# A change to a kernel

A Trainium2 kernel in Tile for eight cores. Each change is traced through the code before it is run; then its result is given, and at the end why.

## The inputs

From the reference program:

~~~python
kernel_name = 'mk_prb_d1_jaxref_r4_e89807'
_drawn_inputs = setup_float32
def setup_float32(seed: int=0):
    np.random.seed(seed)
    _w = jnp.asarray
    def _L0_attn_setup():
        import jax, jax.numpy as jnp
        import numpy as np
        B, T, D, H, R = (1, 1024, 256, 16, 64)
        HD = D // H
        STD = 0.02
        def _low_rank_proj(x, a, b):
            mid = jnp.einsum('btd,hdr->bhtr', x, a)
            return jnp.einsum('bhtr,hrd->bhtd', mid, b)
        key = jax.random.key(0)
        ks = jax.random.split(key, 8)
        return {'hidden_states': jax.random.normal(ks[0], (B, T, D), jnp.float32), 'q_a': STD * jax.random.normal(ks[1], (H, D, R), jnp.float32), 'q_b': STD * jax.random.normal(ks[2], (H, R, HD), jnp.float32), 'k_a': STD * jax.random.normal(ks[3], (H, D, R), jnp.float32), 'k_b': STD * jax.random.normal(ks[4], (H, R, HD), jnp.float32), 'v_w': STD * jax.random.normal(ks[5], (D, D), jnp.float32), 'v_b': jnp.zeros((D,), jnp.float32), 'o_w': STD * jax.random.normal(ks[6], (D, D), jnp.float32), 'o_b': jnp.zeros((D,), jnp.float32)}
    _L0_attn_in = _L0_attn_setup()
    def _L0_ffn_setup():
        import jax, jax.numpy as jnp
        import numpy as np
        N_EXPERT_CAPACITY = 2
        key = jax.random.key(0)
        k1, k2, k3, k4 = jax.random.split(key, 4)
        B, S, D, E, F = (8, 256, 256, 8, 512)
        x = jax.random.normal(k1, (B, S, D), dtype=jnp.float32)
        choice_w = jax.random.uniform(k2, (E, D), dtype=jnp.float32, minval=-1.0, maxval=1.0) * (1.0 / np.sqrt(D))
        w1 = jax.random.uniform(k3, (E, D, F), dtype=jnp.float32, minval=-1.0, maxval=1.0) * (1.0 / np.sqrt(D))
        w2 = jax.random.uniform(k4, (E, F, D), dtype=jnp.float32, minval=-1.0, maxval=1.0) * (1.0 / np.sqrt(F))
        return {'x': x, 'choice_w': choice_w, 'w1': w1, 'w2': w2}
    _L0_ffn_in = _L0_ffn_setup()
    _d = {'L0_attn_hidden_states': _L0_attn_in['hidden_states'], 'L0_attn_q_a': _L0_attn_in['q_a'], 'L0_attn_q_b': _L0_attn_in['q_b'], 'L0_attn_k_a': _L0_attn_in['k_a'], 'L0_attn_k_b': _L0_attn_in['k_b'], 'L0_attn_v_w': _L0_attn_in['v_w'], 'L0_attn_v_b': _L0_attn_in['v_b'], 'L0_attn_o_w': _L0_attn_in['o_w'], 'L0_attn_o_b': _L0_attn_in['o_b'], 'L0_ffn_choice_w': _L0_ffn_in['choice_w'], 'L0_ffn_w1': _L0_ffn_in['w1'], 'L0_ffn_w2': _L0_ffn_in['w2']}
    _x0 = _d['L0_attn_hidden_states']
    _d['L0_attn_hidden_states'] = jax.random.normal(jax.random.fold_in(jax.random.key(0), 1), (16, 512, 256), dtype=_x0.dtype)
    del _x0
    return _d
def setup_float32(seed=0):
    import zlib
    import numpy as np
    out = dict(_drawn_inputs(seed))
    spreads = {'L0_attn_v_b': (0.0, 0.292), 'L0_attn_o_b': (0.0, 0.1)}
    factors = {'L0_attn_q_a': 8.0,
     'L0_attn_q_b': 8.0,
     'L0_attn_k_a': 8.0,
     'L0_attn_k_b': 8.0,
     'L0_attn_v_w': 4.8}
    for name, (base, spread) in spreads.items():
        noise = np.random.default_rng([zlib.crc32(name.encode()), seed]).standard_normal(out[name].shape)
        drawn = base * np.exp(spread * noise) if base else spread * noise
        out[name] = jnp.asarray(drawn.astype(out[name].dtype))
    for name, factor in factors.items():
        out[name] = (out[name] * factor).astype(out[name].dtype)
    return out
def setup_inputs():
    return {k: jnp.asarray(v).astype(jnp.bfloat16) for k, v in setup_float32(0).items()}
~~~

## The kernel

This version passes the check below.

~~~python
from itertools import chain
import concourse.bass as bass
import concourse.tile as tile
from concourse import mybir
from concourse.masks import make_identity
F32 = mybir.dt.float32
BF = mybir.dt.bfloat16
I32 = mybir.dt.int32
ACT = mybir.ActivationFunctionType
ALU = mybir.AluOpType
AX = mybir.AxisListType
CORES = ("core_a", "core_b", "hbm")
SHIFT = 26.0
def input_shard_spec():
    return {"L0_attn_hidden_states": (CORES, None, None)}
def kernel(tc, ins, outs):
    nc = tc.nc
    V, A, G, PE, SY = nc.vector, nc.scalar, nc.gpsimd, nc.tensor, nc.sync
    x = ins["L0_attn_hidden_states"]
    out = outs[0]
    NB = 2
    with (
        tc.sbuf_pool(name="cst", bufs=1) as cst,
        tc.sbuf_pool(name="wrk", bufs=2) as wrk,
        tc.sbuf_pool(name="ptp", bufs=20) as ptp,
        tc.psum_pool(name="psc", bufs=2) as psc,
        tc.psum_pool(name="psm", bufs=2) as psm,
        tc.psum_pool(name="psy", bufs=1) as psy,
        tc.tile_pool(name="drm", bufs=1, space=bass.MemoryType.DRAM) as drm,
    ):
        def sb(shape, dt, name):
            return cst.tile(shape, dt, name=name)
        early_cm = tc.sbuf_pool(name="early", bufs=1)
        early = early_cm.__enter__()
        def eb(shape, dt, name):
            return early.tile(shape, dt, name=name)
        def mps(shape, dt, name="mps"):
            return psm.tile(shape, dt, name=name, tag="mps")
        x_sb = sb([128, 8, 256], BF, "x_sb")
        qa = eb([128, 32, 64], BF, "qa")
        ka = eb([128, 32, 64], BF, "ka")
        qb = eb([128, 16, 16], BF, "qb")
        kb = eb([128, 16, 16], BF, "kb")
        vw = eb([128, 2, 256], BF, "vw")
        ow = sb([128, 2, 256], BF, "ow")
        cw = eb([8, 256], BF, "cw")
        vb = sb([128, 2], BF, "vb")
        ob = sb([128, 256], BF, "ob")
        w1 = sb([128, 8, 2, 512], BF, "w1")
        w2 = sb([128, 8, 4, 256], BF, "w2")
        xv = x[:, :, :].rearrange("b (t p) d -> p (b t) d", p=128)
        kav = ins["L0_attn_k_a"][:, :, :].flatten().rearrange("(p j r) -> p j r", p=128, j=32)
        qav = ins["L0_attn_q_a"][:, :, :].flatten().rearrange("(p j r) -> p j r", p=128, j=32)
        SY.dma_start(out=x_sb[:, 0:4], in_=xv[:, 0:4])
        SY.dma_start(out=ka[0:64], in_=kav[0:64])
        SY.dma_start(out=qa[0:64], in_=qav[0:64])
        SY.dma_start(out=x_sb[:, 4:8], in_=xv[:, 4:8])
        for (t_, n_) in ((kb, "L0_attn_k_b"), (qb, "L0_attn_q_b")):
            src = ins[n_][:, :, :].rearrange("h r e -> r h e")
            for hh in range(2):
                SY.dma_start(out=t_[64 * hh : 64 * hh + 64], in_=src)
        SY.dma_start(out=cw[:], in_=ins["L0_ffn_choice_w"][:, :])
        SY.dma_start(out=ka[64:128], in_=kav[64:128])
        SY.dma_start(out=qa[64:128], in_=qav[64:128])
        SY.dma_start(out=vw[:], in_=ins["L0_attn_v_w"][:, :].rearrange("(a p) i -> p a i", p=128))
        SY.dma_start(out=ow[:], in_=ins["L0_attn_o_w"][:, :].rearrange("(a p) i -> p a i", p=128))
        with nc.allow_non_contiguous_dma(reason="512-byte bias vector"):
            SY.dma_start(out=vb[:], in_=ins["L0_attn_v_b"][:].rearrange("(a p) -> p a", p=128))
        SY.dma_start(out=ob[:], in_=ins["L0_attn_o_b"][:].partition_broadcast(128))
        for e in range(8):
            SY.dma_start(out=w1[:, e], in_=ins["L0_ffn_w1"][e].rearrange("(p h) f -> p h f", h=2))
        SY.dma_start(out=w2[:, 0:4], in_=ins["L0_ffn_w2"][0:4].rearrange("e (a p) d -> p e a d", p=128))
        SY.dma_start(out=w2[:, 4:8], in_=ins["L0_ffn_w2"][4:8].rearrange("e (a p) d -> p e a d", p=128))
        ident = sb([128, 128], BF, "ident")
        make_identity(nc, ident[:])
        ip_i = sb([128, 1], I32, "ip_i")
        G.iota(ip_i[:], pattern=[[0, 1]], base=0, channel_multiplier=1)
        tmp_i = sb([128, 1], I32, "tmp_i")
        maskO = sb([128, 1], F32, "maskO")
        maskE = sb([128, 1], F32, "maskE")
        shb = sb([128, 1], F32, "shb")
        G.memset(shb[:], -SHIFT)
        warm = sb([128, 1], F32, "warm")
        A.activation(warm[:], shb[:], ACT.Exp)
        vpad = sb([128, NB * 4, 16, 32], BF, "vpad")
        V.memset(vpad[:], 0.0)
        identf = sb([128, 128], F32, "identf")
        make_identity(nc, identf[:])
        ones = sb([128, 128], BF, "ones")
        G.memset(ones[:], 1.0)
        onespad = sb([128, 4, 32], BF, "onespad")
        G.memset(onespad[:], 0.0)
        for i in range(4):
            G.memset(onespad[:, i, 8 * i : 8 * i + 8], 1.0)
        iota_p = sb([128, 1], F32, "iota_p")
        row_i = eb([128, 128], I32, "row_i")
        G.iota(row_i[:], pattern=[[1, 128]], base=1, channel_multiplier=0)
        iota_row = sb([128, 128], BF, "iota_row")
        tmp_i2 = sb([128, 1], I32, "tmp_i2")
        c1 = sb([128, 1], F32, "c1")
        bd_i = eb([128, 128], I32, "bd_i")
        G.iota(bd_i[:], pattern=[[1, 128]], base=128, channel_multiplier=-1)
        bd_i2 = eb([128, 128], I32, "bd_i2")
        bd = sb([128, 128], BF, "bd")
        st = sb([128, 8, 6], F32, "st")
        mv = sb([128, 8, 2], F32, "mv")
        rstd = sb([128, 8], F32, "rstd")
        xn = sb([128, 8, 256], BF, "xn")
        va = sb([128, 8], F32, "va")
        si = sb([128, 8], I32, "si")
        sq = sb([128, 8], F32, "sq")
        def stats(i):
            V.bn_stats(st[:, i], x_sb[:, i])
            V.bn_aggr(mv[:, i], st[:, i])
        def newton(b):
            bs = slice(4 * b, 4 * b + 4)
            V.tensor_scalar(va[:, bs], mv[:, bs, 1], 1e-5, None, ALU.add)
            yield
            V.tensor_scalar(si[:, bs], va[:, bs].bitcast(I32), 1, None, ALU.logical_shift_right)
            yield
            V.tensor_scalar(rstd[:, bs].bitcast(I32), si[:, bs], -1.0, float(0x5F3759DF), ALU.mult, ALU.add)
            yield
            for _ in range(3):
                V.tensor_tensor(sq[:, bs], rstd[:, bs], rstd[:, bs], ALU.mult)
                yield
                V.scalar_tensor_tensor(sq[:, bs], sq[:, bs], -0.5, va[:, bs], ALU.mult, ALU.mult)
                yield
                V.scalar_tensor_tensor(rstd[:, bs], sq[:, bs], 1.5, rstd[:, bs], ALU.add, ALU.mult)
                yield
        def dsl(ap2, H):
            return ap2.rearrange("p (m h) -> p h m", h=2)[:, H]
        xT = eb([128, 2, 1024], BF, "xT")
        xnT = sb([128, 2, 1024], BF, "xnT")
        def xpose(src, dst, b, e0, e1):
            tp = mps([128, 2, 512], BF)
            for i in range(4):
                for H in range(2):
                    PE.transpose(tp[:, H, 128 * i : 128 * i + 128], dsl(src[:, b * 4 + i], H), ident[:])
            sl = slice(512 * b, 512 * b + 512)
            if e0 is e1 is A:
                A.copy(dst[:, :, sl], tp[:])
            else:
                for H, e in enumerate((e0, e1)):
                    if e is A:
                        A.copy(dst[:, H, sl], tp[:, H])
                    else:
                        V.tensor_copy(dst[:, H, sl], tp[:, H])
        WT = {}
        aTs = {}
        def w_xpose(nm, g):
            a_ = ka if nm == "k" else qa
            ps = slice(64 * g, 64 * g + 64)
            tp = psc.tile([128, 16, 64], BF, name="tp", tag="sc")
            aT = eb([128, 64, 16], BF, f"aT{nm}{g}")
            for jh in range(2):
                for jj in range(8 * jh, 8 * jh + 8):
                    PE.transpose(tp[:, jj], a_[ps, 2 * jj : 2 * jj + 2, :].rearrange("p a r -> p (a r)"), ident[ps, ps])
                A.copy(aT[:, :, 8 * jh : 8 * jh + 8], tp[:, 8 * jh : 8 * jh + 8].rearrange("p j d -> p d j"))
            aTs[nm, g] = aT
        def w_fold(nm, g, tags, eng):
            b_ = kb if nm == "k" else qb
            aT = aTs[nm, g]
            for H in range(2):
                wp = psy.tile([128, 128], F32, name="wp", tag=tags[H]) if tags else mps([128, 128], F32)
                for h in range(8):
                    PE.matmul(
                        wp[:, 16 * h : 16 * h + 16],
                        lhsT=aT[64 * H : 64 * H + 64, 8 * h : 8 * h + 8, :].rearrange("r d j -> r (d j)"),
                        rhs=b_[64 * H : 64 * H + 64, 8 * g + h, :],
                        start=True, stop=True,
                    )
                w_ = sb([128, 128], BF, f"W{nm}{g}{H}")
                if eng is A:
                    A.copy(w_[:], wp[:])
                else:
                    V.tensor_copy(w_[:], wp[:])
                WT[nm, g, H] = w_
        qT = sb([128, 2, 1024], BF, "qT")
        kE = sb([128, 2, 1024], BF, "kE")
        kO = sb([128, 2, 1024], BF, "kO")
        def proj_qk(b, g, qeng=None):
            for nm in ("k", "q"):
                pp = mps([128, 512], F32)
                for H in range(2):
                    PE.matmul(pp[:], lhsT=WT[nm, g, H][:], rhs=xnT[:, H, 512 * b : 512 * b + 512], start=(H == 0), stop=(H == 1))
                sl = slice(512 * b, 512 * b + 512)
                if nm == "q":
                    if qeng is A:
                        A.copy(qT[:, g, sl], pp[:])
                    else:
                        V.tensor_copy(qT[:, g, sl], pp[:])
                else:
                    kt = wrk.tile([128, 512], BF, name="kt")
                    A.copy(kt[:], pp[:])
                    V.tensor_scalar(kE[:, g, sl], kt[:], maskE[:], None, ALU.mult)
                    V.tensor_scalar(kO[:, g, sl], kt[:], maskO[:], None, ALU.mult)
        vT = sb([128, 2, 256], BF, "vT")
        def proj_v(b):
            for s2 in range(2):
                pp = mps([128, 2, 256], F32)
                for s in range(2):
                    t = b * 4 + s2 * 2 + s
                    for H in range(2):
                        PE.matmul(pp[:, s], lhsT=xnT[:, H, 128 * t : 128 * t + 128], rhs=vT[:, H], start=(H == 0), stop=(H == 1))
                t0 = b * 4 + s2 * 2
                src = pp[:].rearrange("p s (hp par e) -> p (s hp) par e", par=2, e=16)
                dst = vpad[:, t0 : t0 + 2].rearrange("p s (hp par) w -> p (s hp) (par w)", par=2)
                for par in range(2):
                    V.tensor_copy(dst[:, :, par * 48 : par * 48 + 16], src[:, :, par])
        lps = mps
        cwT = sb([128, 2, 8], BF, "cwT")
        sew = sb([128, 8], F32, "sew")
        with tc.manual_schedule(engines={mybir.EngineType.PE, mybir.EngineType.Activation, mybir.EngineType.DVE}):
            for i in range(4):
                stats(i)
            xpose(x_sb, xT, 0, A, A)
            w_xpose("k", 0)
            n0 = newton(0)
            for _ in range(3):
                next(n0)
            V.tensor_scalar(tmp_i[:], ip_i[:], 16, None, ALU.bitwise_and)
            next(n0)
            V.tensor_scalar(maskO[:], tmp_i[:], 16.0, None, ALU.is_equal)
            next(n0)
            V.tensor_scalar(maskE[:], tmp_i[:], 0.0, None, ALU.is_equal)
            next(n0)
            V.tensor_scalar(tmp_i2[:], ip_i[:], 4, None, ALU.logical_shift_right)
            next(n0)
            V.tensor_scalar(c1[:], tmp_i2[:], 1.0, None, ALU.add)
            next(n0)
            V.tensor_scalar(bd_i2[:], bd_i[:], 15, None, ALU.bitwise_and)
            next(n0)
            V.tensor_scalar(bd[:], bd_i2[:], 0.0, None, ALU.is_equal)
            for _ in n0:
                pass
            w_xpose("q", 0)
            w_fold("k", 0, "YL", A)
            for i in range(4):
                V.tensor_scalar(xn[:, i], x_sb[:, i], mv[:, i, 0:1], rstd[:, i : i + 1], ALU.subtract, ALU.mult)
            xpose(x_sb, xT, 1, A, A)
            w_fold("q", 0, "YL", A)
            stats(4)
            stats(5)
            xpose(xn, xnT, 0, A, V)
            stats(6)
            stats(7)
            tpc = lps([128, 2, 8], BF)
            for H in range(2):
                PE.transpose(tpc[:, H], dsl(cw[:], H), ident[0:8, 0:8])
            V.tensor_copy(cwT[:], tpc[:])
            proj_qk(0, 0, A)
            rp = lps([128, 9, 8], F32)
            for H in range(2):
                PE.matmul(rp[:, 8], lhsT=ones[:], rhs=cwT[:, H], start=(H == 0), stop=(H == 1))
            for i in range(8):
                for H in range(2):
                    PE.matmul(rp[:, i], lhsT=xT[:, H, 128 * i : 128 * i + 128], rhs=cwT[:, H], start=(H == 0), stop=(H == 1))
            for _ in newton(1):
                pass
        yu = sb([128, 2, NB, 512], BF, "yu")
        yT = sb([128, 2, NB, 512], BF, "yT")
        pts = {}
        Ls = {}
        us = {}
        late_cm = tc.sbuf_pool(name="late", bufs=1, reuse_waits="tile")
        def lb(shape, dt, name):
            return late.tile(shape, dt, name=name)
        units = [(b, g, qd, kind) for b in range(NB) for g in range(2) for qd in range(2) for kind in range(5)]
        def score(i):
            b, g, qd, kind = units[i]
            rr = (2 * qd, 2 * qd + 1)
            u = psc.tile([128, 2, 512], F32, name="u", tag="sc")
            pt = ptp.tile([128, 2, 512], BF, name="pt")
            us[i] = u, pt
            if kind < 2:
                items = [(0, kind, 0)]
            elif kind < 4:
                items = [(0, kind - 2, 1), (384, kind - 2, 3)]
            else:
                items = [(0, 0, 2), (256, 1, 2)]
            for c0, par, j in items:
                kk = kE if par == 0 else kO
                n = 512 - 128 * j
                for bank in range(2):
                    r = rr[bank]
                    PE.matmul(
                        u[:, bank, c0 : c0 + n],
                        lhsT=kk[32 * r : 32 * r + 32, g, 512 * b + 128 * j : 512 * b + 128 * j + 128],
                        rhs=qT[32 * r : 32 * r + 32, g, 512 * b + 128 * j : 512 * b + 512],
                        start=True, stop=True, skip_group_check=True,
                    )
                    pts[b, g, r, par, j] = (pt, bank, c0)
        def expo(i):
            u, pt = us.pop(i)
            kind = units[i][3]
            A.activation(pt[:], u[:], ACT.Exp, bias=shb[:], scale=0.25)
            if kind < 2:
                aps = [(pt[:, :, 0:128], [[0, 2], [1, 128]])]
            elif kind < 4:
                aps = [(pt[:, :, 0:128], [[0, 2], [1, 128]]), (pt[:, :, 384:512], [[0, 2], [1, 128]])]
            else:
                blk = pt[:].rearrange("p a (c t) -> p a c t", c=2)[:, :, :, 0:128]
                aps = [(blk, [[0, 2], [0, 2], [1, 128]])]
            for blk, pat in aps:
                G.affine_select(out=blk, in_=blk, pattern=pat, compare_op=ALU.is_ge, fill=0.0, base=0, channel_multiplier=-1)
        def av(b, g):
            if g == 0:
                Ls[b] = psy.tile([128, 512], F32, name="L", tag="L")
            L = Ls[b]
            Y = psy.tile([128, 512], F32, name="Y", tag="Y")
            for j in range(4):
                for par in range(2):
                    for dst, isL in ((Y, 0), (L, 1)):
                        for r in range(4):
                            pt, bank, c0 = pts[b, g, r, par, j]
                            n = 512 - 128 * j
                            h = g * 8 + 2 * r + par
                            first = j == 0 and par == 0 and (not isL or g == 0)
                            last = j == 3 and par == 1 and (not isL or g == 1)
                            PE.matmul(
                                dst[32 * r : 32 * r + 32, 128 * j : 512],
                                lhsT=onespad[:, 2 * g + par] if isL else vpad[:, b * 4 + j, h],
                                rhs=pt[:, bank, c0 : c0 + n],
                                start=first, stop=last, skip_group_check=True,
                            )
                    if (j, par) != (3, 1):
                        yield
            V.tensor_copy(yu[:, g, b], Y[:])
            yield
        def norm(b):
            L = Ls[b]
            Lsb = wrk.tile([128, 512], F32, name="Lsb")
            A.copy(Lsb[:], L[:])
            yield
            ltp = mps([128, 4, 128], F32)
            for t in range(4):
                PE.transpose(ltp[:, t], Lsb[:, 128 * t : 128 * t + 128], identf[:])
            rl = wrk.tile([128, 4, 16], F32, name="rl")
            V.reciprocal(rl[:], ltp[:].rearrange("p t (c k) -> p t c k", k=8)[:, :, :, 0])
            rlb = wrk.tile([128, 4, 2, 4, 2, 16], BF, name="rlb")
            for t in range(4):
                for g in range(2):
                    V.tensor_copy(
                        rlb[:, t, g],
                        rl[:, t].rearrange("p (r g c) -> p g r c", r=4, g=2)[:, g][:, :, :, None].to_broadcast([128, 4, 2, 16]),
                    )
            yield
            yield
            for g in range(2):
                R = mps([128, 512], F32)
                for t in range(4):
                    PE.matmul(R[:, 128 * t : 128 * t + 128], lhsT=rlb[:, t, g].rearrange("p r c e -> p (r c e)"), rhs=ident[:], start=True, stop=True)
                V.tensor_tensor(yT[:, g, b], yu[:, g, b], R[:], ALU.mult)
                yield
        def g_vT():
            tpv = mps([128, 4, 128], BF)
            for H in range(2):
                for a in range(2):
                    PE.transpose(tpv[:, H * 2 + a], dsl(vw[:, a], H), ident[:])
            yield
            V.tensor_copy(vT[:].rearrange("p h (a o) -> p (h a) o", a=2), tpv[:])
        def g_w(nm):
            a_, b_ = (ka, kb) if nm == "k" else (qa, qb)
            ps = slice(64, 128)
            tp = mps([128, 16, 64], BF)
            aT = eb([128, 64, 16], BF, f"aT{nm}1")
            for jh in range(2):
                for jj in range(8 * jh, 8 * jh + 8):
                    PE.transpose(tp[:, jj], a_[ps, 2 * jj : 2 * jj + 2, :].rearrange("p a r -> p (a r)"), ident[ps, ps])
                yield
                A.copy(aT[:, :, 8 * jh : 8 * jh + 8], tp[:, 8 * jh : 8 * jh + 8].rearrange("p j d -> p d j"))
            yield
            aTs[nm, 1] = aT
            w_fold(nm, 1, None, V)
            yield
        def g_proj_v(b):
            for s2 in range(2):
                pp = mps([128, 2, 256], F32)
                for s in range(2):
                    t = b * 4 + s2 * 2 + s
                    for H in range(2):
                        PE.matmul(pp[:, s], lhsT=xnT[:, H, 128 * t : 128 * t + 128], rhs=vT[:, H], start=(H == 0), stop=(H == 1))
                t0 = b * 4 + s2 * 2
                src = pp[:].rearrange("p s (hp par e) -> p (s hp) par e", par=2, e=16)
                dst = vpad[:, t0 : t0 + 2].rearrange("p s (hp par) w -> p (s hp) (par w)", par=2)
                for par in range(2):
                    V.tensor_copy(dst[:, :, par * 48 : par * 48 + 16], src[:, :, par])
                yield
        def g_proj_qk(b, g):
            sl = slice(512 * b, 512 * b + 512)
            for nm in ("k", "q"):
                pp = mps([128, 512], F32)
                for H in range(2):
                    PE.matmul(pp[:], lhsT=WT[nm, g, H][:], rhs=xnT[:, H, sl], start=(H == 0), stop=(H == 1))
                yield
                if nm == "q":
                    V.tensor_copy(qT[:, g, sl], pp[:])
                else:
                    kt = wrk.tile([128, 512], BF, name="kt")
                    A.copy(kt[:], pp[:])
                    V.tensor_scalar(kE[:, g, sl], kt[:], maskE[:], None, ALU.mult)
                    V.tensor_scalar(kO[:, g, sl], kt[:], maskO[:], None, ALU.mult)
        def g_xnT1():
            tp = mps([128, 2, 512], BF)
            for i in range(4):
                for H in range(2):
                    PE.transpose(tp[:, H, 128 * i : 128 * i + 128], dsl(xn[:, 4 + i], H), ident[:])
            yield
            A.copy(xnT[:, 0, 512:1024], tp[:, 0])
            V.tensor_copy(xnT[:, 1, 512:1024], tp[:, 1])
        lg = eb([128, 8, 8], F32, "lg")
        t1 = eb([128, 8, 8], F32, "t1")
        m8 = sb([128, 8], F32, "m8")
        s8 = sb([128, 8], F32, "s8")
        prob = eb([128, 8, 8], F32, "prob")
        probh = sb([128, 8, 8], BF, "probh")
        prep = eb([128, 4, 8, 2, 8], F32, "prep")
        VV = eb([128, 512], F32, "VV")
        lo = sb([128, 1], F32, "lo")
        thr = sb([128, 1], F32, "thr")
        base = sb([128, 1], F32, "base")
        cnt = sb([128, 1], F32, "cnt")
        ind = sb([128, 1], BF, "ind")
        junk = eb([128, 512], BF, "junk")
        msk = eb([128, 512], F32, "msk")
        cum = eb([128, 512], F32, "cum")
        zer = eb([128, 512], BF, "zer")
        pos = eb([128, 512], BF, "pos")
        posT = sb([128, 4, 16], BF, "posT")
        posd = drm.tile([16, 512], BF, name="posd")
        def g_router():
            V.tensor_copy(sew[:], rp[:, 8])
            V.tensor_tensor(t1[:], mv[:, :, 0:1].to_broadcast([128, 8, 8]), sew[:, None, :].to_broadcast([128, 8, 8]), ALU.mult)
            V.tensor_tensor(lg[:], rp[:, 0:8], t1[:], ALU.subtract)
            V.tensor_tensor(lg[:], lg[:], rstd[:, :, None].to_broadcast([128, 8, 8]), ALU.mult)
            V.tensor_reduce(m8[:], lg[:], AX.X, ALU.max)
            V.tensor_tensor(lg[:], lg[:], m8[:, :, None].to_broadcast([128, 8, 8]), ALU.subtract)
            yield
            A.activation(lg[:], lg[:], ACT.Exp)
            V.tensor_reduce(s8[:], lg[:], AX.X, ALU.add)
            V.reciprocal(s8[:], s8[:])
            V.tensor_tensor(prob[:], lg[:], s8[:, :, None].to_broadcast([128, 8, 8]), ALU.mult)
            pv = prob[:].rearrange("p (b t) e -> p t b e", b=2)
            for t in range(4):
                V.tensor_copy(prep[:, t], pv[:, t][:, None].to_broadcast([128, 8, 2, 8]))
            V.tensor_scalar(probh[:], prob[:], 0.5, None, ALU.mult)
            yield
            yield
            vps = mps([128, 512], F32)
            for t in range(4):
                PE.transpose(vps[:, 128 * t : 128 * t + 128], prep[:, t].rearrange("p r b e -> p (r b e)"), identf[:])
            V.tensor_copy(VV[:], vps[:])
            w = 1.0 / 9.0
            V.memset(lo[:], 0.0)
            V.tensor_scalar(thr[:], c1[:], w, lo[:], ALU.mult, ALU.add)
            NIT = 8
            for it in range(NIT):
                V.tensor_scalar(junk[:], VV[:], thr[:], None, ALU.is_ge, ALU.add, accum_out=cnt[:])
                V.tensor_scalar(ind[:], cnt[:], 127.5, None, ALU.is_ge)
                yield
                npz = mps([128, 1], F32)
                PE.matmul(npz[:], lhsT=bd[:], rhs=ind[:], start=True, stop=True)
                if it < NIT - 1:
                    V.tensor_scalar(base[:], c1[:], w / 9.0, lo[:], ALU.mult, ALU.add)
                    V.scalar_tensor_tensor(thr[:], npz[:], w, base[:], ALU.mult, ALU.add)
                V.scalar_tensor_tensor(lo[:], npz[:], w, lo[:], ALU.mult, ALU.add)
                w = w / 9.0
            V.tensor_scalar(msk[:], VV[:], lo[:], None, ALU.is_ge)
            V.tensor_tensor_scan(cum[:], msk[:], zer[:], 0.0, ALU.add, ALU.add)
            V.tensor_tensor(pos[:], cum[:], msk[:], ALU.mult)
            SY.dma_start(out=posd[:], in_=pos[0:16])
            yield
            ptps = mps([128, 4, 128], BF)
            for t in range(4):
                PE.transpose(ptps[:, t], pos[:, 128 * t : 128 * t + 128], ident[:])
            V.tensor_copy(posT[:], ptps[:, :, 0:16])
            yield
        gsb = sb([128, 16], F32, "gsb")
        hTs = {}
        ohT = sb([128, 16, 512], BF, "ohT")
        def g_dispatch(b):
            oh = wrk.tile([128, 4, 8, 128], BF, name="oh", bufs=1)
            for t in range(4):
                V.tensor_tensor(
                    oh[:, t],
                    iota_row[:, None, :].to_broadcast([128, 8, 128]),
                    posT[:, t, b * 8 : b * 8 + 8, None].to_broadcast([128, 8, 128]),
                    ALU.is_equal,
                )
            for eq in range(2):
                for H in range(2):
                    pp = mps([128, 4, 128], F32)
                    for t in range(4):
                        PE.matmul(pp[:], lhsT=dsl(xn[:, b * 4 + t], H), rhs=oh[:, t, 4 * eq : 4 * eq + 4], start=(t == 0), stop=(t == 3))
                        if t == 1:
                            yield
                    V.tensor_copy(xin[:, H, 4 * eq : 4 * eq + 4, b], pp[:])
                    yield
            gp = mps([128, 8], F32)
            for e in range(8):
                for t in range(4):
                    PE.matmul(gp[:, e : e + 1], lhsT=oh[:, t, e], rhs=probh[:, b * 4 + t, e : e + 1], start=(t == 0), stop=(t == 3))
            V.tensor_copy(gsb[:, b * 8 : b * 8 + 8], gp[:])
            yield
        def g_h(e, ps=None):
            hT = late.tile([128, 4, 256], BF, name=f"hT{e}")
            for f2 in range(2):
                hp = mps([128, 2, 256], F32)
                for f in range(2):
                    for H in range(2):
                        PE.matmul(hp[:, f], lhsT=w1[:, e, H, 256 * f2 + 128 * f : 256 * f2 + 128 * f + 128], rhs=xin[:, H, e], start=(H == 0), stop=(H == 1))
                yield
                th = late.tile([128, 2, 256], BF, name="th", bufs=3)
                A.activation(th[:], hp[:], ACT.Tanh, scale=0.5)
                V.scalar_tensor_tensor(hT[:, 2 * f2 : 2 * f2 + 2], th[:], 1.0, hp[:], ALU.add, ALU.mult)
            hTs[e] = hT
        owT = sb([128, 2, 256], BF, "owT")
        bias = sb([128, 256], F32, "bias")
        def g_bias():
            tpo = mps([128, 4, 128], BF)
            for gi in range(2):
                for a in range(2):
                    PE.transpose(tpo[:, gi * 2 + a], ow[:, a, 128 * gi : 128 * gi + 128], ident[:])
            V.tensor_copy(owT[:].rearrange("p g (a o) -> p (g a) o", a=2), tpo[:])
            vbb = wrk.tile([128, 2, 128], BF, name="vbb", bufs=1)
            V.tensor_copy(vbb[:], vb[:, :, None].to_broadcast([128, 2, 128]))
            yield
            bps = mps([128, 256], F32)
            for gi in range(2):
                PE.matmul(bps[:], lhsT=vbb[:, gi], rhs=owT[:, gi], start=(gi == 0), stop=(gi == 1))
            V.tensor_tensor(bias[:], bps[:], ob[:], ALU.add)
            yield
        def g_ohT(c):
            posbc = wrk.tile([128, 4, 512], BF, name="posbc")
            SY.dma_start(out=posbc[:], in_=posd[4 * c : 4 * c + 4, :].flatten().partition_broadcast(128).rearrange("p (a t) -> p a t", a=4))
            for i in range(4):
                V.tensor_scalar(ohT[:, 4 * c + i], posbc[:, i], iota_p[:], None, ALU.is_equal)
        G.memset(zer[:], 0.0)
        V.tensor_scalar(iota_p[:], ip_i[:], 1.0, None, ALU.add)
        V.tensor_copy(iota_row[:], row_i[:])
        for i in range(4, 8):
            G.tensor_scalar(xn[:, i], x_sb[:, i], mv[:, i, 0:1], rstd[:, i : i + 1], ALU.subtract, ALU.mult)
        queue = [
            (0, g_vT()), (0, g_w("k")), (0, g_w("q")), (0, g_proj_v(0)), (5, g_proj_qk(0, 1)),
            (9, g_xnT1()), (10, g_proj_qk(1, 0)), (10, g_proj_v(1)), (11, av(0, 0)),
            (21, av(0, 1)), (22, g_proj_qk(1, 1)), (22, chain(g_dispatch(0), g_dispatch(1))), (24, norm(0)),
            (31, av(1, 0)), (32, g_h(0)), (32, g_h(1)), (32, g_h(2)), (32, g_h(3)), (32, g_h(4)),
        ]
        ROUTER_AT = [0, 1, 2, 3, 5, 6, 8, 9, 11, 12, 14, 15, 19, 20]
        router = g_router()
        active = []
        with tc.manual_schedule(engines={mybir.EngineType.PE, mybir.EngineType.Activation}):
            score(0)
            for i in range(40):
                if i + 1 < 40:
                    score(i + 1)
                expo(i)
                for _ in range(ROUTER_AT.count(i)):
                    next(router, None)
                if i == 21:
                    for _ in router:
                        pass
                    early_cm.__exit__(None, None, None)
                    late = late_cm.__enter__()
                    xin = lb([128, 2, 8, 2, 128], BF, "xin")
                while queue and queue[0][0] <= i:
                    active.append(queue.pop(0)[1])
                n = 0
                while active and n < 2:
                    for gen in active[:2]:
                        n += 1
                        if next(gen, "end") == "end":
                            active.remove(gen)
                            n -= 1
            for _, gen in queue:
                active.append(gen)
            tail = [av(1, 1)] + active + [norm(1), g_h(5), g_h(6), g_h(7), g_bias()]
            while tail:
                for gen in tail[:2]:
                    if next(gen, "end") == "end":
                        tail.remove(gen)
            for c in range(4):
                g_ohT(c)
        every = [w1[:, 2 * i : 2 * i + 2].rearrange("p e h f -> p (e h f)").rearrange("p (r d) -> p r d", r=8) for i in range(4)]
        every += [t_[:].rearrange("p g t -> p (g t)").rearrange("p (r d) -> p r d", r=8) for t_ in (qT, kE, kO, xnT)]
        mine = [lb([128, 256], BF, f"mine{i}") for i in range(8)]
        y = lb([128, 8, 2, 256], BF, "y")
        outv = out[:, :, :].rearrange("(r b) (t p) d -> b t p r d", b=2, p=128)
        with tc.collective(replica_groups=[list(range(8))], shared_outs=[w1[:], qT[:], kE[:], kO[:], xnT[:]], sems=8) as cc:
            for b in range(NB):
                for eh in range(2):
                    yp = psc.tile([128, 4, 256], F32, name="yp", tag="sc")
                    for e4 in range(4):
                        e = eh * 4 + e4
                        for f in range(4):
                            PE.matmul(yp[:, e4], lhsT=hTs[e][:, f, 128 * b : 128 * b + 128], rhs=w2[:, e, f], start=(f == 0), stop=(f == 3))
                    for e4 in range(4):
                        e = eh * 4 + e4
                        g_ = gsb[:, b * 8 + e : b * 8 + e + 1]
                        A.activation(y[:, e, b], yp[:, e4], ACT.Copy, scale=g_)
                for t in range(4):
                    i = b * 4 + t
                    op = mps([128, 256], F32)
                    PE.matmul(op[:], lhsT=ident[:], rhs=x_sb[:, i], start=True, stop=False)
                    for g in range(2):
                        PE.matmul(op[:], lhsT=yT[:, g, b, 128 * t : 128 * t + 128], rhs=owT[:, g], start=False, stop=False)
                    for e in range(8):
                        PE.matmul(op[:], lhsT=ohT[:, b * 8 + e, 128 * t : 128 * t + 128], rhs=y[:, e, b], start=False, stop=(e == 7))
                    V.tensor_tensor(mine[i][:], op[:], bias[:], ALU.add)
                    inc = cc.remote_dma_broadcast_einops(every[i], mine[i][:], remote_sem=cc.sems[i], repeat="R p f -> S p R f")
                    cc.wait_inc(cc.sems[i], inc, acquire=[every[i]])
                    SY.dma_start(out=outv[b, t], in_=every[i])
        late_cm.__exit__(None, None, None)
~~~

## The check

Each version is built for the chip and then run in the instruction-level simulator with its race detector on. The run must end, and the outputs must be finite and agree with the reference within bounds. A version can fail by a data race, a semaphore race, a deadlock, NaN or inf, wrong values, a read of memory that it has not written, or a refusal by the build. The simulator fills memory that was never written with NaN and refuses most reads of bytes that still belong to an earlier tile. Tile gives a tile its slot at its first write; tiles of one tag take their slots in the order in which the code first writes them, while other ready work may be reordered; a deadlock over slots is found when the kernel is built.

## Change 1, to the kernel above

~~~diff
--- before.py
+++ after.py
@@ -88,10 +88,10 @@
         make_identity(nc, identf[:])
         ones = sb([128, 128], BF, "ones")
         G.memset(ones[:], 1.0)
-        onespad = sb([128, 4, 32], BF, "onespad")
+        onespad = sb([128, 8, 32], BF, "onespad")
         G.memset(onespad[:], 0.0)
-        for i in range(4):
-            G.memset(onespad[:, i, 8 * i : 8 * i + 8], 1.0)
+        for i in range(8):
+            G.memset(onespad[:, i, 4 * i : 4 * i + 4], 1.0)
         iota_p = sb([128, 1], F32, "iota_p")
         row_i = eb([128, 128], I32, "row_i")
         G.iota(row_i[:], pattern=[[1, 128]], base=1, channel_multiplier=0)
@@ -207,7 +207,8 @@
                 dst = vpad[:, t0 : t0 + 2].rearrange("p s (hp par) w -> p (s hp) (par w)", par=2)
                 for par in range(2):
                     V.tensor_copy(dst[:, :, par * 48 : par * 48 + 16], src[:, :, par])
-        lps = mps
+        def lps(shape, dt):
+            return psy.tile(shape, dt, name="lps", tag="L")
         cwT = sb([128, 2, 8], BF, "cwT")
         sew = sb([128, 8], F32, "sew")
         with tc.manual_schedule(engines={mybir.EngineType.PE, mybir.EngineType.Activation, mybir.EngineType.DVE}):
@@ -265,7 +266,7 @@
         late_cm = tc.sbuf_pool(name="late", bufs=1, reuse_waits="tile")
         def lb(shape, dt, name):
             return late.tile(shape, dt, name=name)
-        units = [(b, g, qd, kind) for b in range(NB) for g in range(2) for qd in range(2) for kind in range(5)]
+        units = [(b, g, qd, kind) for g in range(2) for b in range(NB) for qd in range(2) for kind in range(5)]
         def score(i):
             b, g, qd, kind = units[i]
             rr = (2 * qd, 2 * qd + 1)
@@ -303,55 +304,60 @@
                 aps = [(blk, [[0, 2], [0, 2], [1, 128]])]
             for blk, pat in aps:
                 G.affine_select(out=blk, in_=blk, pattern=pat, compare_op=ALU.is_ge, fill=0.0, base=0, channel_multiplier=-1)
-        def av(b, g):
-            if g == 0:
-                Ls[b] = psy.tile([128, 512], F32, name="L", tag="L")
-            L = Ls[b]
-            Y = psy.tile([128, 512], F32, name="Y", tag="Y")
+        def av(b, g, what="YL"):
+            if "L" in what and (b, g) == (0, 0):
+                Ls[0] = psy.tile([128, 512], F32, name="L", tag="L")
+            if "Y" in what:
+                Y = psy.tile([128, 512], F32, name="Y", tag="Y")
             for j in range(4):
                 for par in range(2):
-                    for dst, isL in ((Y, 0), (L, 1)):
+                    for isL in range(2):
+                        if "YL"[isL] not in what:
+                            continue
+                        dst = Ls[0] if isL else Y
                         for r in range(4):
                             pt, bank, c0 = pts[b, g, r, par, j]
                             n = 512 - 128 * j
                             h = g * 8 + 2 * r + par
-                            first = j == 0 and par == 0 and (not isL or g == 0)
-                            last = j == 3 and par == 1 and (not isL or g == 1)
+                            first = j == 0 and par == 0 and (not isL or (b, g) == (0, 0))
+                            last = j == 3 and par == 1 and (not isL or (b, g) == (1, 1))
                             PE.matmul(
                                 dst[32 * r : 32 * r + 32, 128 * j : 512],
-                                lhsT=onespad[:, 2 * g + par] if isL else vpad[:, b * 4 + j, h],
+                                lhsT=onespad[:, 4 * b + 2 * g + par] if isL else vpad[:, b * 4 + j, h],
                                 rhs=pt[:, bank, c0 : c0 + n],
                                 start=first, stop=last, skip_group_check=True,
                             )
                     if (j, par) != (3, 1):
                         yield
-            V.tensor_copy(yu[:, g, b], Y[:])
-            yield
-        def norm(b):
-            L = Ls[b]
-            Lsb = wrk.tile([128, 512], F32, name="Lsb")
-            A.copy(Lsb[:], L[:])
+            if "Y" in what:
+                V.tensor_copy(yu[:, g, b], Y[:])
+            yield
+        def norm():
+            L = Ls[0]
+            Lsb = wrk.tile([128, 512], F32, name="Lsb", bufs=1)
+            A.copy(Lsb[:, 0:256], L[:, 0:256])
+            V.tensor_copy(Lsb[:, 256:512], L[:, 256:512])
             yield
             ltp = mps([128, 4, 128], F32)
             for t in range(4):
                 PE.transpose(ltp[:, t], Lsb[:, 128 * t : 128 * t + 128], identf[:])
-            rl = wrk.tile([128, 4, 16], F32, name="rl")
-            V.reciprocal(rl[:], ltp[:].rearrange("p t (c k) -> p t c k", k=8)[:, :, :, 0])
-            rlb = wrk.tile([128, 4, 2, 4, 2, 16], BF, name="rlb")
+            rl = wrk.tile([128, 4, 32], F32, name="rl", bufs=1)
+            V.reciprocal(rl[:], ltp[:].rearrange("p t (c k) -> p t c k", k=4)[:, :, :, 0])
+            rlb = wrk.tile([128, 4, 2, 2, 4, 2, 16], BF, name="rlb", bufs=1)
             for t in range(4):
+                src = rl[:, t].rearrange("p (r b g c) -> p b g r c", r=4, b=2, g=2)
+                for b in range(NB):
+                    for g in range(2):
+                        V.tensor_copy(rlb[:, t, b, g], src[:, b, g][:, :, :, None].to_broadcast([128, 4, 2, 16]))
+            yield
+            yield
+            for b in range(NB):
                 for g in range(2):
-                    V.tensor_copy(
-                        rlb[:, t, g],
-                        rl[:, t].rearrange("p (r g c) -> p g r c", r=4, g=2)[:, g][:, :, :, None].to_broadcast([128, 4, 2, 16]),
-                    )
-            yield
-            yield
-            for g in range(2):
-                R = mps([128, 512], F32)
-                for t in range(4):
-                    PE.matmul(R[:, 128 * t : 128 * t + 128], lhsT=rlb[:, t, g].rearrange("p r c e -> p (r c e)"), rhs=ident[:], start=True, stop=True)
-                V.tensor_tensor(yT[:, g, b], yu[:, g, b], R[:], ALU.mult)
-                yield
+                    R = mps([128, 512], F32)
+                    for t in range(4):
+                        PE.matmul(R[:, 128 * t : 128 * t + 128], lhsT=rlb[:, t, b, g].rearrange("p r c e -> p (r c e)"), rhs=ident[:], start=True, stop=True)
+                    V.tensor_tensor(yT[:, g, b], yu[:, g, b], R[:], ALU.mult)
+                    yield
         def g_vT():
             tpv = mps([128, 4, 128], BF)
             for H in range(2):
@@ -368,7 +374,7 @@
                 for jj in range(8 * jh, 8 * jh + 8):
                     PE.transpose(tp[:, jj], a_[ps, 2 * jj : 2 * jj + 2, :].rearrange("p a r -> p (a r)"), ident[ps, ps])
                 yield
-                A.copy(aT[:, :, 8 * jh : 8 * jh + 8], tp[:, 8 * jh : 8 * jh + 8].rearrange("p j d -> p d j"))
+                V.tensor_copy(aT[:, :, 8 * jh : 8 * jh + 8], tp[:, 8 * jh : 8 * jh + 8].rearrange("p j d -> p d j"))
             yield
             aTs[nm, 1] = aT
             w_fold(nm, 1, None, V)
@@ -406,8 +412,7 @@
                 for H in range(2):
                     PE.transpose(tp[:, H, 128 * i : 128 * i + 128], dsl(xn[:, 4 + i], H), ident[:])
             yield
-            A.copy(xnT[:, 0, 512:1024], tp[:, 0])
-            V.tensor_copy(xnT[:, 1, 512:1024], tp[:, 1])
+            V.tensor_copy(xnT[:, :, 512:1024], tp[:])
         lg = eb([128, 8, 8], F32, "lg")
         t1 = eb([128, 8, 8], F32, "t1")
         m8 = sb([128, 8], F32, "m8")
@@ -443,10 +448,10 @@
             pv = prob[:].rearrange("p (b t) e -> p t b e", b=2)
             for t in range(4):
                 V.tensor_copy(prep[:, t], pv[:, t][:, None].to_broadcast([128, 8, 2, 8]))
-            V.tensor_scalar(probh[:], prob[:], 0.5, None, ALU.mult)
-            yield
-            yield
-            vps = mps([128, 512], F32)
+            V.tensor_scalar(probh[:], prob[:], 1.0, None, ALU.mult)
+            yield
+            yield
+            vps = lps([128, 512], F32)
             for t in range(4):
                 PE.transpose(vps[:, 128 * t : 128 * t + 128], prep[:, t].rearrange("p r b e -> p (r b e)"), identf[:])
             V.tensor_copy(VV[:], vps[:])
@@ -458,7 +463,7 @@
                 V.tensor_scalar(junk[:], VV[:], thr[:], None, ALU.is_ge, ALU.add, accum_out=cnt[:])
                 V.tensor_scalar(ind[:], cnt[:], 127.5, None, ALU.is_ge)
                 yield
-                npz = mps([128, 1], F32)
+                npz = lps([128, 1], F32)
                 PE.matmul(npz[:], lhsT=bd[:], rhs=ind[:], start=True, stop=True)
                 if it < NIT - 1:
                     V.tensor_scalar(base[:], c1[:], w / 9.0, lo[:], ALU.mult, ALU.add)
@@ -502,17 +507,14 @@
                     PE.matmul(gp[:, e : e + 1], lhsT=oh[:, t, e], rhs=probh[:, b * 4 + t, e : e + 1], start=(t == 0), stop=(t == 3))
             V.tensor_copy(gsb[:, b * 8 : b * 8 + 8], gp[:])
             yield
-        def g_h(e, ps=None):
+        def g_h(e):
             hT = late.tile([128, 4, 256], BF, name=f"hT{e}")
-            for f2 in range(2):
-                hp = mps([128, 2, 256], F32)
-                for f in range(2):
-                    for H in range(2):
-                        PE.matmul(hp[:, f], lhsT=w1[:, e, H, 256 * f2 + 128 * f : 256 * f2 + 128 * f + 128], rhs=xin[:, H, e], start=(H == 0), stop=(H == 1))
-                yield
-                th = late.tile([128, 2, 256], BF, name="th", bufs=3)
-                A.activation(th[:], hp[:], ACT.Tanh, scale=0.5)
-                V.scalar_tensor_tensor(hT[:, 2 * f2 : 2 * f2 + 2], th[:], 1.0, hp[:], ALU.add, ALU.mult)
+            hp = psc.tile([128, 4, 256], F32, name="hp", tag="sc")
+            for f in range(4):
+                for H in range(2):
+                    PE.matmul(hp[:, f], lhsT=w1[:, e, H, 128 * f : 128 * f + 128], rhs=xin[:, H, e], start=(H == 0), stop=(H == 1))
+            yield
+            A.activation(hT[:], hp[:], ACT.Silu)
             hTs[e] = hT
         owT = sb([128, 2, 256], BF, "owT")
         bias = sb([128, 256], F32, "bias")
@@ -539,19 +541,26 @@
         V.tensor_scalar(iota_p[:], ip_i[:], 1.0, None, ALU.add)
         V.tensor_copy(iota_row[:], row_i[:])
         for i in range(4, 8):
-            G.tensor_scalar(xn[:, i], x_sb[:, i], mv[:, i, 0:1], rstd[:, i : i + 1], ALU.subtract, ALU.mult)
+            (V if i < 6 else G).tensor_scalar(xn[:, i], x_sb[:, i], mv[:, i, 0:1], rstd[:, i : i + 1], ALU.subtract, ALU.mult)
+        due = {
+            10: chain(g_xnT1(), g_proj_qk(1, 0)),
+            20: chain(g_w("k"), g_w("q"), g_proj_qk(0, 1)),
+            30: g_proj_qk(1, 1),
+        }
         queue = [
-            (0, g_vT()), (0, g_w("k")), (0, g_w("q")), (0, g_proj_v(0)), (5, g_proj_qk(0, 1)),
-            (9, g_xnT1()), (10, g_proj_qk(1, 0)), (10, g_proj_v(1)), (11, av(0, 0)),
-            (21, av(0, 1)), (22, g_proj_qk(1, 1)), (22, chain(g_dispatch(0), g_dispatch(1))), (24, norm(0)),
-            (31, av(1, 0)), (32, g_h(0)), (32, g_h(1)), (32, g_h(2)), (32, g_h(3)), (32, g_h(4)),
+            (0, g_vT()), (1, g_proj_v(0)), (4, due[10]), (8, g_proj_v(1)),
+            (10, due[20]), (11, av(0, 0, "Y")),
+            (17, av(0, 0, "L")), (21, av(1, 0)), (22, due[30]), (25, chain(g_dispatch(0), g_dispatch(1))), (31, av(0, 1)),
+            (35, g_bias()),
         ]
-        ROUTER_AT = [0, 1, 2, 3, 5, 6, 8, 9, 11, 12, 14, 15, 19, 20]
+        ROUTER_AT = [0, 2, 3, 4, 6, 7, 9, 10, 12, 13, 14, 16, 20, 20]
         router = g_router()
         active = []
         with tc.manual_schedule(engines={mybir.EngineType.PE, mybir.EngineType.Activation}):
             score(0)
             for i in range(40):
+                for _ in due.get(i + 1, ()):
+                    pass
                 if i + 1 < 40:
                     score(i + 1)
                 expo(i)
@@ -565,16 +574,12 @@
                     xin = lb([128, 2, 8, 2, 128], BF, "xin")
                 while queue and queue[0][0] <= i:
                     active.append(queue.pop(0)[1])
-                n = 0
-                while active and n < 2:
-                    for gen in active[:2]:
-                        n += 1
-                        if next(gen, "end") == "end":
-                            active.remove(gen)
-                            n -= 1
-            for _, gen in queue:
-                active.append(gen)
-            tail = [av(1, 1)] + active + [norm(1), g_h(5), g_h(6), g_h(7), g_bias()]
+                for gen in active[:2]:
+                    if next(gen, "end") == "end":
+                        active.remove(gen)
+                        if len(active) > 1:
+                            next(active[1])
+            tail = [av(1, 1)] + active + [norm(), chain(*[g_h(e) for e in range(8)])]
             while tail:
                 for gen in tail[:2]:
                     if next(gen, "end") == "end":
~~~

### Trace

1. The diff, hunk by hunk.
 - `onespad` becomes `[128, 8, 32]`, with 4-column blocks of ones.
 - `lps` moves from tag "mps" (psm) to tag "L" (psy, one slot).
 - `units` puts g outside b.
 - `av` gains `what`. There is one L, `Ls[0]`, for all four (b, g), and `norm()` serves both batches; `Lsb`, `rl` and `rlb` get bufs=1.
 - `g_w` and `g_xnT1` copy on `V`.
 - `probh` is scaled by 1.0. `vps` and `npz` use `lps`.
 - `g_h` uses one two-bank "sc" tile and Silu; tag "th" goes.
 - `xn[:, 4:6]` is computed on `V`.
 - `due`, `queue`, `ROUTER_AT`, the step loop and the tail are rewritten.

2. Layout of L. Row 32r + 4(4b+2g+par) + k holds the sum for one (b, g, r, par). In `norm`, k=4 picks c = 8r + 4b + 2g + par, and `"p (r b g c) -> p b g r c"` with sizes 4, 2, 2, 2 unpacks that index. `src[:, b, g]` is [128, 4, 2], broadcast to [128, 4, 2, 16]; the lhsT flattens to 32r + 16c + e. `vpad` places par 1 at width offset 48 - 32 = 16, so `yu` uses the same rows. Values agree.

3. Flags on L. `first` holds only for (0,0), j=0, par=0: four matmuls, one per quadrant r, each covering all 512 columns. Later matmuls on a quadrant add to set bits; the zero columns of `onespad` add 0 to other rows. The Trainium skill's PSUM page says `first_mm` clears the bank for the written quadrants, so correctness needs that step to precede every other L matmul in PE order. Step 5 gives the order.

4. Slot "L" (one buffer). Its users are the `wp` of two folds, `tpc`, `rp`, `vps`, eight `npz`, then L. Router calls: call 1 reads `rp` (i=0); call 4 writes `vps` (i=4); calls 5 to 12 use npz 0 to 7. Entry 12 of `ROUTER_AT` is 16, so npz7 is emitted at i=16; `av(0,0,"L")` enters at 17. Calls 13 and 14 use only `ptps` (mps). Every earlier holder has its reader emitted before the next write, so no cycle forms here.

5. The generator loop by hand. Does `next(active[1])`, which has no default, ever hit an exhausted generator, and does any Y open while another is open?
 - i=0,1: g_vT ends at 1, one entry is left, then proj_v(0) runs and ends at i=3.
 - i=4 to 7: due[10], three yields, ends. The drain at i=9 finds nothing.
 - i=8 to 10: proj_v(1); at 10 it ends and due[20] takes its call 1.
 - i=11 to 18: due[20] calls 2 to 9, Y of (0,0) calls 1 to 8; call 8 copies Y.
 - i=19: the drain finishes due[20]. The loop removes it, and `active[1]` is the L generator, call 1. Y then ends.
 - i=20: L call 2. i=21: L call 3, av(1,0) call 1.
 - i=26: L call 8. At 27 L ends and `active[1]` is due[30], fresh. i=28: av(1,0) call 8, due[30] call 2.
 - i=29: the drain finishes due[30]; av(1,0) ends; `active[1]` is the dispatch chain, call 1. The exhausted due[30] sits at index 0 and is reached with the default.
 - i=31 to 38: av(0,1) calls 1 to 8. At 39 it ends and `active[1]` is g_bias, call 1.
 No StopIteration occurs. Each Y is copied before the next Y is written, and av(0,1) is over before the tail's av(1,1).

6. Operands of the scores. score(10) is emitted at i=9 after due[10]; score(20) at 19 after due[20] is drained; score(30) at 29 after due[30]. `aTk1` and `aTq1` come from `early`, all used by i=19; the pool closes at 21, with the router finished by call 14 at i=20. `vw`, `ka`, `qa`, `kb`, `qb` have no later reader.

7. The `pt` slots: 20 buffers, and units 0 to 9 are now held until the late L pass. Does `expo(20)` onward wait on a PE instruction stuck behind a score? L call 1 (i=19) is the last read of units 0 and 5; call 2 (i=20) of 1 and 6; call 6 (i=24) of 4 and 9; call 7 (i=25) of 2 and 7; call 8 (i=26) of 3 and 8. `expo(22)` is the sharp place: if it had to take unit 2's slot, it would wait on L call 7. That is behind score(24), which waits for u(22), which `expo(22)` must read: a cycle.
 Slots, however, are allocated from a free pool at the first write, not by fixed rotation. By then 0, 5, 1, 6 are free, so units 20 to 23 fit. av(1,0) call 1 (i=21) frees 10 and 15, call 2 (i=22) frees 11 and 16, so units 24 to 27 fit. L call 6 (i=24) adds 4 and 9, and by i=28 all of units 0 to 19 are free, enough for the last twelve. Each release precedes in PE order the score that depends on it: expo(20) needs L call 1, which comes after score(20) but before score(21). The margin rests on the free pool.

8. Slots of "mps" (two). At most two generators run, each with one open tile; `ptps` at i=20 meets only the L generator, which holds none. In the tail, dispatch holds one; `ltp`, `R` and `bps` are consumed before their yields. Closed.

9. Tail order. Dispatch has had 11 calls; its call 19 ends in round 8, beside av(1,1) call 8. Round 9 ends av(1,1) and runs g_bias. Then norm and the g_h chain run, so `xin` is written and L is complete before their readers are emitted. `hp` uses "sc" after the last `expo`; each is read by Silu before the next but one. Two 256-wide groups per bank run start to stop in turn, so no open sum loses its bits.

10. Values of the FFN. Earlier (tanh(h/2)+1)·h is 2·silu(h), with `probh` at 0.5. Now silu(h) goes with 1.0, so the product is unchanged. The Trainium skill's ScalarE page lists Silu as an activation function.

11. `norm` reads bank L with `A` and with `V`. The PSUM page makes even two reads of one bank and quadrant by two engines a collision. Both reads are on one PSUM tensor, and Tile serializes such same-bank pairs, so they are ordered. The bank was last written by av(1,1).

12. Space and operand legality. `onespad` grows by 256 bytes; `rlb` goes from 2×2048 to 1×4096, `rl` stays at 512, `Lsb` loses 2048, "th" loses 3072: a net drop. PSUM stays 4+2+2 = 8 banks. The `V` copies write bf16 to SBUF from one PSUM input, and the `V` normalise uses two fp32 pointer scalars. All legal.

13. Forecast. No fault is established. The riskiest new access is the write of `pt` for units 22 to 25 while L still reads units 2 to 9; allocation from the free pool, with units 0, 5, 1, 6, 10, 15 already released, closes it. A deadlock there is the leading alternative. A pass is expected.

Verdict before the run: it passes the check (chance of passing: 76 in 100).

### Result

The version passed the check.

## Why change 1 passed

A near version deadlocked:

~~~text
concourse.bass_interp.DeadlockException: Deadlock detected!
Tile lps_881 (needed by I-882, InstMatmult from kernel.py::480) is waiting for a slot of tag 'L' of pool 'psy' (bufs=1); all of that tag's slots are held by L_870.
If the tiles on a line above must be live at the same time, raise bufs= for their tag or give some of them another tag.
Core 0, ins I-883, InstMatmult from kernel.py::480 deadlocked waiting for instruction I-882, InstMatmult from kernel.py::480 to start in instruction I-883
Core 0, ins I-884, InstMatmult from kernel.py::480 deadlocked waiting for instruction I-883, InstMatmult from kernel.py::480 to start in instruction I-884
[cut]
~~~

From that version to this one:

~~~diff
--- before.py
+++ after.py
@@ -476,5 +476,5 @@
             SY.dma_start(out=posd[:], in_=pos[0:16])
             yield
-            ptps = lps([128, 4, 128], BF)
+            ptps = mps([128, 4, 128], BF)
             for t in range(4):
                 PE.transpose(ptps[:, t], pos[:, 128 * t : 128 * t + 128], ident[:])
@@ -542,9 +542,14 @@
         V.tensor_copy(iota_row[:], row_i[:])
         for i in range(4, 8):
-            G.tensor_scalar(xn[:, i], x_sb[:, i], mv[:, i, 0:1], rstd[:, i : i + 1], ALU.subtract, ALU.mult)
+            (V if i < 6 else G).tensor_scalar(xn[:, i], x_sb[:, i], mv[:, i, 0:1], rstd[:, i : i + 1], ALU.subtract, ALU.mult)
+        due = {
+            10: chain(g_xnT1(), g_proj_qk(1, 0)),
+            20: chain(g_w("k"), g_w("q"), g_proj_qk(0, 1)),
+            30: g_proj_qk(1, 1),
+        }
         queue = [
-            (0, g_vT()), (1, g_proj_v(0)), (6, g_xnT1()), (7, g_proj_qk(1, 0)), (8, g_proj_v(1)),
-            (10, chain(g_w("k"), g_w("q"), g_proj_qk(0, 1))), (11, av(0, 0, "Y")),
-            (17, av(0, 0, "L")), (21, av(1, 0)), (22, chain(g_proj_qk(1, 1), g_dispatch(0), g_dispatch(1))), (31, av(0, 1)),
+            (0, g_vT()), (1, g_proj_v(0)), (4, due[10]), (8, g_proj_v(1)),
+            (10, due[20]), (11, av(0, 0, "Y")),
+            (17, av(0, 0, "L")), (21, av(1, 0)), (22, due[30]), (25, chain(g_dispatch(0), g_dispatch(1))), (31, av(0, 1)),
             (35, g_bias()),
         ]
@@ -555,4 +560,6 @@
             score(0)
             for i in range(40):
+                for _ in due.get(i + 1, ()):
+                    pass
                 if i + 1 < 40:
                     score(i + 1)
~~~

The result rests on who may still ask for the single "L" slot once the long-lived sum `Ls[0]` holds it. The generator `av(0, 0, "L")` makes its first call at i=19. The sum then stays open until the `stop` matmuls of `av(1, 1)` in the tail, and `norm()` reads it after that. Any write to another "L" tile emitted between that first call and the last matmuls of `av(1, 1)` would stand earlier in the fixed PE order than the matmuls that must finish before the slot is free.

`ROUTER_AT` places router calls 4 to 12, which write `vps` and the eight `npz`, at i=4 to i=16, before the sum opens. Call 13 comes at i=20, after it. It stays clear of the slot because it writes `ptps = mps([128, 4, 128], BF)`.

The near version had `ptps = lps([128, 4, 128], BF)`. Its message names a tile `lps_881`, wanted by the matmult I-882 and blocked because `L_870` holds the slot; counted from the hunk header, the source line is the `PE.transpose` into `ptps`. The transposes wait for a sum whose remaining matmuls stand behind them on PE. Tile's slot rule, as the message reports it, decides the case. Tile found the deadlock at build time, so no program existed.

On a chip. No chip run of this version is shown, and a pass in the simulator leaves that open.

The trace in hindsight. The forecast was right. Step 4 decided it: it placed the router calls by i, put npz7 at i=16 before the L generator enters at 17, and noted "Calls 13 and 14 use only `ptps` (mps)". Step 5 gave the opening of L at i=19. Recounted, the calls, the slots and the bytes agree, except for one range in step 13. When `pt` is written for units 22 to 25, the L pass no longer reads units 5 and 6, which step 7 and the same sentence of step 13 list as released; of "units 2 to 9" only 2 to 4 and 7 to 9 are still to be read at unit 22. The slip does not touch the forecast. Step 13 chose the `pt` slots as the riskiest place; the near version broke at `ptps`, which steps 4 and 8 had already closed. The pass settles the doubt of step 7 over the `pt` slots for this build only; a fixed rotation of slots was not run.

To carry over. When short-lived PSUM tiles are moved onto the one-slot tag of a long accumulation, place every allocation of that tag on the emission timeline and check that none falls between the sum's first write and its last read.
